# A change to a kernel

A Trainium2 kernel in raw Bass. Each change is traced through the code before it is run; then its result is given, and at the end why.

## The inputs

The reference program's inputs, by name, type and shape:

~~~text
dense_ctx: float32 [2048, 16]
ids: int32 [2048, 40]
tbl_0: float32 [1000, 32]
tbl_1: float32 [12500, 32]
tbl_2: float32 [1250, 32]
tbl_3: float32 [1250, 32]
tbl_4: float32 [12500, 32]
tbl_5: float32 [125000, 32]
tbl_6: float32 [125000, 32]
tbl_7: float32 [125000, 32]
tbl_8: float32 [12500, 32]
tbl_9: float32 [1250, 32]
tbl_10: float32 [1000, 32]
tbl_11: float32 [12500, 32]
tbl_12: float32 [12500, 32]
tbl_13: float32 [12500, 32]
tbl_14: float32 [125000, 32]
tbl_15: float32 [125000, 32]
tbl_16: float32 [1250, 32]
tbl_17: float32 [125000, 32]
tbl_18: float32 [12500, 32]
tbl_19: float32 [12500, 32]
tbl_20: float32 [12500, 32]
tbl_21: float32 [12500, 32]
tbl_22: float32 [1250, 32]
tbl_23: float32 [1250, 32]
tbl_24: float32 [1000, 32]
tbl_25: float32 [12500, 32]
tbl_26: float32 [12500, 32]
tbl_27: float32 [1250, 32]
tbl_28: float32 [1250, 32]
tbl_29: float32 [12500, 32]
tbl_30: float32 [1000, 32]
tbl_31: float32 [12500, 32]
tbl_32: float32 [12500, 32]
tbl_33: float32 [12500, 32]
tbl_34: float32 [1000, 32]
tbl_35: float32 [12500, 32]
tbl_36: float32 [1250, 32]
tbl_37: float32 [1250, 32]
tbl_38: float32 [1000, 32]
tbl_39: float32 [1000, 32]
W_top1: float32 [796, 512]
b_top1: float32 [512]
W_top2: float32 [512, 256]
b_top2: float32 [256]
W_top3: float32 [256, 1]
L0_rec_bilinear_matrices: float32 [780, 32, 32]
~~~

## The kernel

This version passes the check below.

~~~python
import numpy as np
import concourse.bass as bass
import concourse.mybir as mybir
from contextlib import ExitStack
F32 = mybir.dt.float32
F16 = mybir.dt.float16
BF16 = mybir.dt.bfloat16
I32 = mybir.dt.int32
ALU = mybir.AluOpType
ACT = mybir.ActivationFunctionType
P = 128
FIELDS, DIM = 40, 32
BATCH, DENSE = 2048, 16
H1, H2 = 512, 256
CF = P // DIM
CHUNKS = FIELDS // CF
PAIRS = FIELDS * (FIELDS - 1) // 2
ROWS = [256, 512, 512, 512, 256]
OFF = [sum(ROWS[:o]) for o in range(len(ROWS))]
BLOCKS = len(ROWS)
NB = max(ROWS)
SUBS = NB // P
assert sum(ROWS) == BATCH
CHUNK_OF_STEP = [CHUNKS - 1 - c for c in range(CHUNKS)]
UNITS = [(a, J) for a in CHUNK_OF_STEP for J in range(CHUNKS - 1, a - 1, -1)]
NU = len(UNITS)
FIRST_UNIT = [UNITS.index((a, CHUNKS - 1)) for a in CHUNK_OF_STEP]
UPT = 8
ZT = (NU + UPT - 1) // UPT
DENSE_SLOT = UPT - 1
assert NU % UPT == UPT - 1 and DENSE == CF * CF
def slot_runs():
    runs = []
    for t in range(ZT):
        ks = range(t * UPT, min(NU, (t + 1) * UPT))
        for a in CHUNK_OF_STEP:
            js = [UNITS[k][1] for k in ks if UNITS[k][0] == a]
            if js:
                first = min(k for k in ks if UNITS[k][0] == a) - t * UPT
                runs.append((t, a, min(js), max(js), first))
    return runs
RUNS = slot_runs()
SLOT = {(a, J): slot + J - lo for _, a, lo, hi, slot in RUNS for J in range(lo, hi + 1)}
def rows_of(k):
    a, J = UNITS[k]
    return range(CF - 1) if a == J else range(CF)
def half_rows(ks, h):
    return [r for r in range(2 * h, 2 * h + 2) if any(r in rows_of(k) for k in ks)]
CYCLES, FIRST_CYCLE = [], []
for _o in range(BLOCKS):
    _k = 0
    FIRST_CYCLE.append(len(CYCLES))
    while _k < NU:
        _ks = [_k]
        while (len(_ks) * ROWS[_o] < NB and _ks[-1] + 1 < NU and (_ks[-1] + 1) % UPT
               and UNITS[_ks[-1] + 1][0] == UNITS[_k][0]):
            _ks.append(_ks[-1] + 1)
        CYCLES.append((_o, _ks))
        _k += len(_ks)
G = len(CYCLES)
FIRST_CYCLE.append(G)
CYCLE_OF = {(o, k): g for g, (o, ks) in enumerate(CYCLES) for k in ks}
def pair(i, j):
    return i * (FIELDS - 1) - i * (i - 1) // 2 + (j - i - 1)
W_WIDTH = [P * (CHUNKS - a) for a in CHUNK_OF_STEP]
W_START = [sum(W_WIDTH[:c]) for c in range(CHUNKS)]
W_COLS = sum(W_WIDTH)
W1_LOADS = []
for _t, _a, _lo, _hi, _slot in RUNS:
    for _i in range(CF * _a, CF * _a + CF):
        _j = max(CF * _lo, _i + 1)
        if _j < CF * _hi + CF:
            W1_LOADS.append((_t, DIM * (_i - CF * _a) + CF * _slot + _j - CF * _lo, pair(_i, _j), CF * _hi + CF - _j))
for _r in range(CF):
    W1_LOADS.append((ZT - 1, DIM * _r + CF * DENSE_SLOT, PAIRS + CF * _r, CF))
MLP_LOADS = len(W1_LOADS) + 4
KC, KP = 10, 125
LOOKED = [36, 37, 38, 39, 0, 2, 3]
GROUPS = [(9, [36, 37, 38, 39]), (0, [0, 2, 3])]
VOCAB = {36: 1250, 37: 1250, 38: 1000, 39: 1000, 0: 1000, 2: 1250, 3: 1250}
GATHERED = [[f for f in range(CF) if CF * a + f not in LOOKED] for a in CHUNK_OF_STEP]
GROUP_OF_STEP = {CHUNK_OF_STEP.index(a): q for q, (a, _) in enumerate(GROUPS)}
RINGED = [J for J in CHUNK_OF_STEP if J not in [a for a, _ in GROUPS]]
LOOK_COL = {(o, J): sum(ROWS[:o]) * len(GROUPS) + ROWS[o] * q for o in range(BLOCKS) for q, (J, _) in enumerate(GROUPS)}
MLP_DEPTH = [ZT] * (H1 // P) + [H1 // P] * (H2 // P) + [H2 // P]
RESULTS = len(MLP_DEPTH)
JOBS = [("look", 0, 0)]
MISC_AT = {g: [] for g in range(-1, G)}
def depth(job):
    return KC if job[0] == "look" else MLP_DEPTH[job[2]]
def place(jobs, first, last):
    weight = {job: 3 * NB if job[0] == "look" else 4 * ROWS[job[1]] for job in jobs}
    total = sum(weight[job] * depth(job) for job in jobs)
    done = 0
    for job in jobs:
        JOBS.append(job)
        for i in range(depth(job)):
            MISC_AT[first + done * (last - first) // total].append(job + (i,))
            done += weight[job]
def mlp_jobs(o, js=range(RESULTS)):
    return [("mlp", o, j) for j in js]
place([("look", 0, 1), ("look", 1, 0), ("look", 1, 1), ("look", 2, 0), ("look", 2, 1), ("look", 3, 0)],
      0, FIRST_CYCLE[1] * 3 // 4)
place(mlp_jobs(0, range(4)) + [("look", 3, 1)] + mlp_jobs(0, range(4, RESULTS)) + [("look", 4, 0), ("look", 4, 1)],
      FIRST_CYCLE[1], FIRST_CYCLE[1] + 22)
for _o in range(2, BLOCKS):
    place(mlp_jobs(_o - 1), FIRST_CYCLE[_o], FIRST_CYCLE[_o + 1] - 1)
for _j in range(RESULTS):
    JOBS.append(("mlp", BLOCKS - 1, _j))
JOB = {job: n for n, job in enumerate(JOBS)}
JOB_PARTS = {job: depth(job) for job in JOBS}
LOOK_ORDER = [job[1:] for job in JOBS if job[0] == "look"]
LOOK_PART = {(o, q, k): n * KC + k for n, (o, q) in enumerate(LOOK_ORDER) for k in range(KC)}
assert len(LOOK_ORDER) == len(GROUPS) * BLOCKS
TURN_AT = {g: [] for g in range(-1, G)}
for _o in range(BLOCKS):
    for _c in range(CHUNKS):
        if GATHERED[_c]:
            TURN_AT[max(-1, CYCLE_OF[(_o, FIRST_UNIT[_c])] - (3 if _o else 2))].append((_o, _c))
TURNS = [t for g in range(-1, G) for t in TURN_AT[g]]
TURN = {t: n for n, t in enumerate(TURNS)}
U_SLOTS = 3
U_USERS = []
for _g in range(-1, G):
    if _g + 1 < G:
        U_USERS += [("half", _g + 1, 0), ("half", _g + 1, 1)]
    U_USERS += [("turn",) + t for t in TURN_AT[_g]]
U_USE = {user: n for n, user in enumerate(U_USERS)}
X_SLOTS, R_SLOTS, P_SLOTS, Z_SLOTS, ONES = 10, 12, 6, 10, 4
assert all(sum(m[0] == "look" for m in ms) <= ONES for ms in MISC_AT.values())
def x_slot(o, J):
    return (o * len(RINGED) + RINGED.index(J)) % X_SLOTS
def turned_with(slot, n):
    return sum((ROWS[o] // P) * len(GATHERED[c]) for o, c in TURNS[:n + 1] if TURN[(o, c)] % R_SLOTS == slot)
def dlrm_tower(nc, dense_ctx, ids, tables, W_top1, b_top1, W_top2, b_top2, W_top3, bil, out):
    with ExitStack() as ctx:
        def sb(name, shape, dt=F32):
            return ctx.enter_context(nc.sbuf_tensor(name, shape, dt))
        def ps(name, shape):
            return ctx.enter_context(nc.psum_tensor(name, shape, F32))
        def sem(name):
            return ctx.enter_context(nc.semaphore(name))
        NL = len(LOOKED)
        idx = sb("idx", [P, BATCH // P, FIELDS], I32)
        idx_f = sb("idx_f", [P, BATCH // P, NL])
        idx_wide = [sb(f"idx_wide{q}", [KP, len(fs), NB], F16) for q, (_, fs) in enumerate(GROUPS)]
        row_of = sb("row_of", [P, KC])
        row_of_i = sb("row_of_i", [P, KC], I32)
        tabs = sb("tabs", [P, NL, 3, KC * DIM], BF16)
        ones = sb("ones", [KP, ONES, CF, NB], BF16)
        rows = sb("rows", [P, R_SLOTS, SUBS, CF, DIM])
        x_T = sb("x_T", [P, X_SLOTS, NB])
        x_look = sb("x_look", [P, BATCH * len(GROUPS)])
        W = sb("W", [P, W_COLS])
        prod = sb("prod", [P, P_SLOTS, 2, NB])
        stage = prod[:].rearrange("p s r n -> p (s r n)")[:, 0:NL * KC * DIM].rearrange("p (f n) -> p f n", f=NL)
        rest = prod[:].rearrange("p s r n -> p (s r n)")[:, NL * KC * DIM:2 * NL * KC * DIM].rearrange(
            "p (f n) -> p f n", f=NL)
        z = sb("z", [P, Z_SLOTS, NB])
        W1 = sb("W1", [P, ZT, H1])
        W2 = sb("W2", [P, H1 // P, H2])
        W3 = sb("W3", [P, H2 // P])
        b1 = sb("b1", [P, H1 // P])
        b2 = sb("b2", [P, H2 // P])
        h1 = sb("h1", [P, H1 // P, NB])
        h2 = sb("h2", [P, H2 // P, NB])
        y = sb("y", [1, NB])
        idx_T = h1[:].rearrange("p m n -> p (m n)")[0:NL, :].bitcast(F16)[:, 0:BATCH]
        dense = sb("dense", [P, SUBS, CF, DIM])
        ident = sb("ident", [P, P])
        select = sb("select", [P, 2 * DIM - CF])
        idx_rows = nc.dram_tensor("idx_rows", (NL, BATCH), F16).ap()
        U = ps("U", [P, 2 * U_SLOTS, NB])
        bank_z = ps("bank_z", [P, NB])
        misc = ps("misc", [P, NB])
        ids_loaded = sem("ids_loaded")
        W_zeroed, stage_zeroed, W1_zeroed = sem("W_zeroed"), sem("stage_zeroed"), sem("W1_zeroed")
        dense_zeroed, select_zeroed, constants = sem("dense_zeroed"), sem("select_zeroed"), sem("constants")
        ident_made, row_of_made = sem("ident_made"), sem("row_of_made")
        tabs_landed = [sem(f"tabs_landed{q}") for q in range(len(GROUPS))]
        hi_split, rest_made, mid_split, mid_rest_made, low_split = (
            sem("hi_split"), sem("rest_made"), sem("mid_split"), sem("mid_rest_made"), sem("low_split"))
        idx_f_made, idx_T_full, idx_T_made = sem("idx_f_made"), sem("idx_T_full"), sem("idx_T_made")
        idx_stored = sem("idx_stored")
        wide_landed = [sem(f"wide_landed{q}") for q in range(len(GROUPS))]
        row_of_f_made = sem("row_of_f_made")
        ones_made, ones_used = sem("ones_made"), sem("ones_used")
        gathered = [sem(f"gathered{s}") for s in range(R_SLOTS)]
        turned, turn_kept = sem("turned"), sem("turn_kept")
        W_landed = [sem(f"W_landed{c}") for c in range(CHUNKS)]
        mlp_loaded = sem("mlp_loaded")
        U_made, multiplied, summed = sem("U_made"), sem("multiplied"), sem("summed")
        z_kept, z_read = sem("z_kept"), sem("z_read")
        mlp_full, misc_kept = sem("mlp_full"), sem("misc_kept")
        y_stored = sem("y_stored")
        dense_loaded = sem("dense_loaded")
        block = ctx.enter_context(nc.Block())
        def group_cols(q):
            at = LOOKED.index(GROUPS[q][1][0])
            return slice(at, at + len(GROUPS[q][1]))
        def last_use(n):
            o, i = divmod(n, len(RINGED))
            return 2 * (CYCLE_OF[(o, UNITS.index((0, RINGED[i])))] + 1)
        def x_of(o, J):
            if J in RINGED:
                return x_T[:, x_slot(o, J), 0:ROWS[o]]
            return x_look[:, LOOK_COL[(o, J)]:LOOK_COL[(o, J)] + ROWS[o]]
        @block.sync
        def _(sp):
            sp.dma_start(idx[:], ids.rearrange("(t p) f -> p t f", p=P)).then_inc(ids_loaded, 16)
            def load_W(c):
                for r in range(CF):
                    i = CF * CHUNK_OF_STEP[c] + r
                    if i < FIELDS - 1:
                        sp.dma_start(W[r * DIM:(r + 1) * DIM, W_START[c] + (r + 1) * DIM:W_START[c] + W_WIDTH[c]
                                       ].rearrange("d (j e) -> d j e", e=DIM),
                                     bil[pair(i, i + 1):pair(i, FIELDS - 1) + 1].rearrange("j d e -> d j e")
                                     ).then_inc(W_landed[c], 16)
            def load_tabs(q):
                for f in GROUPS[q][1]:
                    sp.dma_start(stage[0:VOCAB[f] // KC, LOOKED.index(f), :],
                                 tables[f].rearrange("(p k) d -> p (k d)", k=KC)).then_inc(tabs_landed[q], 16)
            def load_wide(o, q):
                if o:
                    sp.wait_ge(ones_made, (LOOK_ORDER.index((o - 1, q)) + 1) * KC)
                sp.dma_start(idx_wide[q][:, :, 0:ROWS[o]],
                             idx_rows[group_cols(q), OFF[o]:OFF[o] + ROWS[o]].partition_broadcast(KP)
                             ).then_inc(wide_landed[q], 16)
            def load_dense(o):
                if o:
                    sp.wait_ge(summed, FIRST_CYCLE[o])
                for t in range(ROWS[o] // P):
                    sp.dma_start(dense[:, t, :, CF * DENSE_SLOT:],
                                 dense_ctx[OFF[o] + t * P:OFF[o] + t * P + P, :].rearrange("p (r s) -> p r s", s=CF)
                                 ).then_inc(dense_loaded, 16)
            def store_y(o):
                sp.wait_ge(misc_kept, JOB[("mlp", o, RESULTS - 1)] + 1)
                sp.dma_start(out[OFF[o]:OFF[o] + ROWS[o], :].rearrange("n o -> o n"), y[0:1, 0:ROWS[o]]
                             ).then_inc(y_stored, 16)
            sp.wait_ge(stage_zeroed, 1)
            load_tabs(0)
            sp.wait_ge(W_zeroed, 1)
            load_W(0)
            load_W(1)
            sp.wait_ge(idx_T_made, 1)
            sp.dma_start(idx_rows[:, :], idx_T).then_inc(idx_stored, 16)
            load_W(2)
            sp.wait_ge(idx_stored, 16)
            load_wide(0, 0)
            load_wide(0, 1)
            load_W(3)
            load_tabs(1)
            sp.wait_ge(dense_zeroed, 1)
            load_dense(0)
            load_wide(1, 0)
            for c in range(4, 6):
                load_W(c)
            load_wide(1, 1)
            for c in range(6, 8):
                load_W(c)
            load_wide(2, 0)
            for c in range(8, CHUNKS):
                load_W(c)
            sp.wait_ge(W1_zeroed, 1)
            for t, row, at, n in W1_LOADS:
                sp.dma_start(W1[row:row + n, t, :], W_top1[at:at + n, :]).then_inc(mlp_loaded, 16)
            load_wide(2, 1)
            sp.dma_start(W2[:], W_top2.rearrange("(m p) n -> p m n", p=P)).then_inc(mlp_loaded, 16)
            with nc.allow_non_contiguous_dma(reason="biases and output column, a few values"):
                sp.dma_start(W3[:], W_top3.rearrange("(m p) o -> p (m o)", p=P)).then_inc(mlp_loaded, 16)
                sp.dma_start(b1[:], b_top1.rearrange("(m p) -> p m", p=P)).then_inc(mlp_loaded, 16)
                sp.dma_start(b2[:], b_top2.rearrange("(m p) -> p m", p=P)).then_inc(mlp_loaded, 16)
            for o in range(3, BLOCKS):
                load_wide(o, 0)
                load_wide(o, 1)
            for o in range(1, BLOCKS):
                load_dense(o)
                store_y(o - 1)
            store_y(BLOCKS - 1)
            sp.wait_ge(y_stored, 16 * BLOCKS)
        @block.gpsimd
        def _(pool):
            nc.gpsimd.memset(ident[:], 0.0).then_inc(ident_made, 1)
            nc.gpsimd.iota(row_of_i[:], pattern=[[1, KC]], base=0, channel_multiplier=KC).then_inc(row_of_made, 1)
            pool.wait_ge(ident_made, 1)
            nc.gpsimd.affine_select(out=ident[:], in_=ident[:], compare_op=ALU.not_equal, fill=1.0, base=0,
                                    pattern=[[-1, P]], channel_multiplier=1).then_inc(ident_made, 1)
            pool.wait_ge(ids_loaded, 16)
            for n, (o, c) in enumerate(TURNS):
                if n >= R_SLOTS:
                    pool.wait_ge(turned, n - R_SLOTS + 1)
                for f in GATHERED[c]:
                    field = CF * CHUNK_OF_STEP[c] + f
                    for t in range(ROWS[o] // P):
                        nc.gpsimd.indirect_dma_start(
                            out=rows[:, n % R_SLOTS, t, f, :], out_offset=None, in_=tables[field][:, :],
                            in_offset=bass.IndirectOffsetOnAxis(
                                ap=idx[:, OFF[o] // P + t, field:field + 1], axis=0),
                        ).then_inc(gathered[n % R_SLOTS], 16)
        @block.scalar
        def _(act):
            def split_tabs(q):
                cols = group_cols(q)
                act.wait_ge(tabs_landed[q], 16 * len(GROUPS[q][1]))
                nc.scalar.activation(tabs[:, cols, 0, :], stage[:, cols, :], ACT.Copy).then_inc(hi_split, 1)
                act.wait_ge(rest_made, q + 1)
                nc.scalar.activation(tabs[:, cols, 1, :], rest[:, cols, :], ACT.Copy).then_inc(mid_split, 1)
            def keep_z(o, t):
                act.wait_ge(summed, CYCLE_OF[(o, min(NU, t * UPT + UPT) - 1)] + 1)
                at = o * ZT + t
                if at >= Z_SLOTS:
                    earlier, part = divmod(at - Z_SLOTS, ZT)
                    if part < ZT - 1:
                        act.wait_ge(z_read, earlier * (ZT - 1) + part + 1)
                    else:
                        act.wait_ge(mlp_full, earlier * RESULTS + H1 // P)
                nc.scalar.activation(z[:, at % Z_SLOTS, 0:ROWS[o]], bank_z[:, 0:ROWS[o]], ACT.Copy
                                     ).then_inc(z_kept, 1)
            def keep_turn(o, c):
                n, N = TURN[(o, c)], ROWS[o]
                at = 2 * (U_USE[("turn", o, c)] % U_SLOTS)
                J = CHUNK_OF_STEP[c]
                if J in RINGED and o * len(RINGED) + RINGED.index(J) >= X_SLOTS:
                    act.wait_ge(multiplied, last_use(o * len(RINGED) + RINGED.index(J) - X_SLOTS))
                act.wait_ge(turned, n + 1)
                lo, hi = DIM * GATHERED[c][0], DIM * GATHERED[c][-1] + DIM
                nc.scalar.activation(x_of(o, J)[lo:hi, :], U[lo:hi, at, 0:N], ACT.Copy).then_inc(turn_kept, 1)
            def keep_look(o, q):
                N, (J, fs) = ROWS[o], GROUPS[q]
                act.wait_ge(ones_used, LOOK_PART[(o, q, KC - 1)] + 1)
                if q == 1:
                    nc.scalar.activation(x_of(o, J)[0:DIM, :], misc[0:DIM, 0:N], ACT.Copy)
                    last = nc.scalar.activation(x_of(o, J)[2 * DIM:, :], misc[2 * DIM:, 0:N], ACT.Copy)
                else:
                    last = nc.scalar.activation(x_of(o, J), misc[:, 0:N], ACT.Copy)
                last.then_inc(misc_kept, 1)
            def keep_mlp(o, j, bank):
                N = ROWS[o]
                act.wait_ge(mlp_full, o * RESULTS + j + 1)
                if j < H1 // P:
                    done = nc.scalar.activation(h1[:, j, 0:N], bank[:, 0:N], ACT.Relu, bias=b1[:, j:j + 1])
                elif j < RESULTS - 1:
                    m = j - H1 // P
                    done = nc.scalar.activation(h2[:, m, 0:N], bank[:, 0:N], ACT.Relu, bias=b2[:, m:m + 1])
                else:
                    if o:
                        act.wait_ge(y_stored, o * 16)
                    done = nc.scalar.activation(y[0:1, 0:N], bank[0:1, 0:N], ACT.Copy)
                done.then_inc(misc_kept, 1)
            act.wait_ge(idx_T_full, 1)
            nc.scalar.activation(idx_T, U[0:NL, 0:BATCH // NB, :].rearrange("p b n -> p (b n)"), ACT.Copy
                                 ).then_inc(idx_T_made, 1)
            split_tabs(0)
            keep_look(0, 0)
            split_tabs(1)
            for g in range(-1, G + 1):
                if g >= 1:
                    o, ks = CYCLES[g - 1]
                    if ks[-1] % UPT == UPT - 1 or ks[-1] == NU - 1:
                        keep_z(o, ks[-1] // UPT)
                if g == G:
                    break
                for kind, o, j, i in MISC_AT[g]:
                    if i == JOB_PARTS[(kind, o, j)] - 1:
                        if kind == "look":
                            keep_look(o, j)
                        else:
                            keep_mlp(o, j, misc)
                for o, c in TURN_AT[g]:
                    keep_turn(o, c)
            for j in range(RESULTS):
                keep_mlp(BLOCKS - 1, j, misc if j == 0 else U[:, j - 1, :])
        @block.vector
        def _(dve):
            nc.vector.memset(stage[:], 0.0).then_inc(stage_zeroed, 1)
            for c in range(CHUNKS):
                zero = nc.vector.memset(W[:, W_START[c]:W_START[c] + P], 0.0)
            zero.then_inc(W_zeroed, 1)
            dve.wait_ge(ids_loaded, 16)
            nc.vector.tensor_copy(idx_f[:, :, 0:4], idx[:, :, 36:40])
            nc.vector.tensor_copy(idx_f[:, :, 4:5], idx[:, :, 0:1])
            nc.vector.tensor_copy(idx_f[:, :, 5:7], idx[:, :, 2:4]).then_inc(idx_f_made, 1)
            dve.wait_ge(row_of_made, 1)
            nc.vector.tensor_copy(row_of[:], row_of_i[:]).then_inc(row_of_f_made, 1)
            nc.vector.memset(dense[:], 0.0).then_inc(dense_zeroed, 1)
            nc.vector.memset(select[:], 0.0).then_inc(select_zeroed, 1)
            dve.wait_ge(select_zeroed, 1)
            for s in range(CF):
                at = CF * (UPT - 1) + s
                last = nc.vector.memset(select[s * DIM:(s + 1) * DIM, at:at + 1], 1.0)
            last.then_inc(constants, 1)
            def split_tabs(q):
                cols = group_cols(q)
                dve.wait_ge(hi_split, q + 1)
                nc.vector.tensor_tensor(rest[:, cols, :], stage[:, cols, :], tabs[:, cols, 0, :], ALU.subtract
                                        ).then_inc(rest_made, 1)
                dve.wait_ge(mid_split, q + 1)
                nc.vector.tensor_tensor(tabs[:, cols, 2, :], rest[:, cols, :], tabs[:, cols, 1, :], ALU.subtract
                                        ).then_inc(low_split, 1)
            def one_hot(o, q, k):
                N, fs = ROWS[o], GROUPS[q][1]
                n = LOOK_PART[(o, q, k)]
                if k == 0:
                    dve.wait_ge(wide_landed[q], 16 * (o + 1))
                if n >= ONES:
                    dve.wait_ge(ones_used, n - ONES + 1)
                nc.vector.tensor_scalar(ones[:, n % ONES, 0:len(fs), 0:N], idx_wide[q][:, :, 0:N],
                                        row_of[0:KP, k:k + 1], None, ALU.is_equal).then_inc(ones_made, 1)
            def multiply(g, h):
                o, ks = CYCLES[g]
                N, R = ROWS[o], len(half_rows(ks, h))
                at = 2 * (U_USE[("half", g, h)] % U_SLOTS)
                if 2 * g + h >= P_SLOTS:
                    dve.wait_ge(summed, (2 * g + h - P_SLOTS) // 2 + 1)
                dve.wait_ge(U_made, 2 * g + h + 1)
                Js = [UNITS[k][1] for k in ks]
                m = 0
                while m < len(ks):
                    n = 1
                    while (m + n < len(ks) and Js[m] in RINGED and Js[m + n] in RINGED
                           and x_slot(o, Js[m + n]) == x_slot(o, Js[m]) + n):
                        n += 1
                    if n > 1:
                        xs = x_T[:, x_slot(o, Js[m]):x_slot(o, Js[m]) + n, 0:N]
                    else:
                        xs = x_of(o, Js[m]).unsqueeze(1)
                    last = nc.vector.tensor_tensor(
                        prod[:, (2 * g + h) % P_SLOTS, 0:R, m * N:(m + n) * N].rearrange("p r (m n) -> p r m n", m=n),
                        U[:, at:at + R, m * N:(m + n) * N].rearrange("p r (m n) -> p r m n", m=n),
                        xs.unsqueeze(1).to_broadcast([P, R, n, N]), ALU.mult)
                    m += n
                last.then_inc(multiplied, 1)
            split_tabs(0)
            dve.wait_ge(row_of_f_made, 1)
            for k in range(KC):
                one_hot(0, 0, k)
            nc.vector.memset(W1[:], 0.0).then_inc(W1_zeroed, 1)
            split_tabs(1)
            dve.wait_ge(low_split, len(GROUPS))
            for g in range(-1, G):
                if g >= 0:
                    multiply(g, 0)
                    multiply(g, 1)
                for kind, o, q, k in MISC_AT.get(g + 1, []):
                    if kind == "look":
                        one_hot(o, q, k)
        @block.tensor
        def _(pe):
            def look(o, q, k):
                N, (J, fs) = ROWS[o], GROUPS[q]
                n, job = LOOK_PART[(o, q, k)], JOB[("look", o, q)]
                if k == 0 and job:
                    pe.wait_ge(misc_kept, job)
                if o == 0 and k == 0:
                    pe.wait_ge(low_split, q + 1)
                pe.wait_ge(ones_made, n + 1)
                for part in range(3):
                    for s, field in enumerate(fs):
                        f = field - CF * J
                        last = nc.tensor.matmul(misc[f * DIM:(f + 1) * DIM, 0:N],
                                                tabs[0:KP, LOOKED.index(field), part, k * DIM:(k + 1) * DIM],
                                                ones[:, n % ONES, s, 0:N],
                                                start=(k == 0 and part == 0), stop=(k == KC - 1 and part == 2),
                                                skip_group_check=True)
                last.then_inc(ones_used, 1)
            def wait_U(user):
                n = U_USE[user]
                if n >= U_SLOTS:
                    prior = U_USERS[n - U_SLOTS]
                    if prior[0] == "half":
                        pe.wait_ge(multiplied, 2 * prior[1] + prior[2] + 1)
                    else:
                        pe.wait_ge(turn_kept, TURN[prior[1:]] + 1)
                return 2 * (n % U_SLOTS)
            def turn(o, c):
                n = TURN[(o, c)]
                at = wait_U(("turn", o, c))
                pe.wait_ge(gathered[n % R_SLOTS], 16 * turned_with(n % R_SLOTS, n))
                for t in range(ROWS[o] // P):
                    for f in GATHERED[c]:
                        last = nc.tensor.matmul(U[f * DIM:(f + 1) * DIM, at, t * P:(t + 1) * P],
                                                rows[:, n % R_SLOTS, t, f, :], ident[:], start=True, stop=True,
                                                skip_group_check=True)
                last.then_inc(turned, 1)
            def project(g):
                o, ks = CYCLES[g]
                N, a = ROWS[o], UNITS[ks[0]][0]
                c = CHUNK_OF_STEP.index(a)
                if ks[0] == FIRST_UNIT[c]:
                    if GATHERED[c]:
                        pe.wait_ge(turn_kept, TURN[(o, c)] + 1)
                    if c in GROUP_OF_STEP:
                        pe.wait_ge(misc_kept, JOB[("look", o, GROUP_OF_STEP[c])] + 1)
                    if o == 0:
                        pe.wait_ge(W_landed[c], 16 * (CF if c else CF - 1))
                first = wait_U(("half", g, 0))
                second = wait_U(("half", g, 1))
                for h, at in enumerate((first, second)):
                    for m, k in enumerate(ks):
                        at_W = W_START[c] + (UNITS[k][1] - a) * P
                        for r in half_rows(ks, h):
                            last = nc.tensor.matmul(U[:, at + r % 2, m * N:(m + 1) * N],
                                                    W[r * DIM:(r + 1) * DIM, at_W:at_W + P],
                                                    x_of(o, a)[r * DIM:(r + 1) * DIM, :],
                                                    start=True, stop=True, skip_group_check=True)
                    last.then_inc(U_made, 1)
            def sum_up(g):
                o, ks = CYCLES[g]
                N, t = ROWS[o], ks[0] // UPT
                if ks[0] % UPT == 0 and g:
                    pe.wait_ge(z_kept, o * ZT + t)
                pe.wait_ge(multiplied, 2 * g + 2)
                for m, k in enumerate(ks):
                    slot = SLOT[UNITS[k]]
                    sel = select[:, CF * (UPT - 1 - slot):CF * (UPT - 1 - slot) + DIM]
                    for r in rows_of(k):
                        users = [q for q in range(t * UPT, min(NU, t * UPT + UPT)) if r in rows_of(q)]
                        last = nc.tensor.matmul(bank_z[r * DIM:(r + 1) * DIM, 0:N], sel,
                                                prod[:, (2 * g + r // 2) % P_SLOTS, r % 2, m * N:(m + 1) * N],
                                                start=(k == users[0]), stop=(k == users[-1] and t < ZT - 1),
                                                skip_group_check=True)
                if ks[-1] == NU - 1:
                    pe.wait_ge(dense_loaded, 16 * sum(ROWS[:o + 1]) // P)
                    for h in range(N // P):
                        for r in range(CF):
                            last = nc.tensor.matmul(bank_z[r * DIM:(r + 1) * DIM, h * P:(h + 1) * P],
                                                    dense[:, h, r, :], ident[:], start=False, stop=True,
                                                    skip_group_check=True)
                last.then_inc(summed, 1)
            def mlp(o, j, t, bank):
                N, depth = ROWS[o], MLP_DEPTH[j]
                if o == 0 and j == 0 and t == 0:
                    pe.wait_ge(mlp_loaded, 16 * MLP_LOADS)
                if j == 0:
                    pe.wait_ge(z_kept, o * ZT + t + 1)
                for q in range(CF if j < RESULTS - 1 else 1):
                    if j < H1 // P:
                        lhs = W1[:, t, j * P + q * DIM:j * P + (q + 1) * DIM]
                        rhs = z[:, (o * ZT + t) % Z_SLOTS, 0:N]
                    elif j < RESULTS - 1:
                        m = j - H1 // P
                        lhs = W2[:, t, m * P + q * DIM:m * P + (q + 1) * DIM]
                        rhs = h1[:, t, 0:N]
                    else:
                        lhs, rhs = W3[:, t:t + 1], h2[:, t, 0:N]
                    res = bank[q * DIM:(q + 1) * DIM, 0:N] if j < RESULTS - 1 else bank[0:1, 0:N]
                    last = nc.tensor.matmul(res, lhs, rhs, start=(t == 0), stop=(t == depth - 1),
                                            skip_group_check=True)
                if t == depth - 1:
                    last.then_inc(mlp_full, 1)
                elif j == H1 // P - 1:
                    last.then_inc(z_read, 1)
            pe.wait_ge(ident_made, 2)
            pe.wait_ge(idx_f_made, 1)
            for t in range(BATCH // P):
                last = nc.tensor.matmul(U[0:NL, t // SUBS, t % SUBS * P:(t % SUBS + 1) * P], idx_f[:, t, :], ident[:],
                                        start=True, stop=True, skip_group_check=True)
            last.then_inc(idx_T_full, 1)
            for k in range(KC):
                look(0, 0, k)
            pe.wait_ge(constants, 1)
            for g in range(-1, G):
                if g + 1 < G:
                    project(g + 1)
                if g >= 1:
                    sum_up(g - 1)
                for kind, o, j, i in MISC_AT[g]:
                    if kind == "look":
                        look(o, j, i)
                    else:
                        if i == 0:
                            pe.wait_ge(misc_kept, JOB[(kind, o, j)])
                        mlp(o, j, i, misc)
                for o, c in TURN_AT[g]:
                    turn(o, c)
            sum_up(G - 1)
            o, n = BLOCKS - 1, JOB[("mlp", BLOCKS - 1, 0)]
            pe.wait_ge(misc_kept, n)
            for t in range(ZT):
                for j in range(H1 // P):
                    mlp(o, j, t, misc if j == 0 else U[:, j - 1, :])
            for t in range(H1 // P):
                pe.wait_ge(misc_kept, n + t + 1)
                for j in (4, 5):
                    mlp(o, j, t, U[:, j - 1, :])
            for t in range(H2 // P):
                pe.wait_ge(misc_kept, n + 4 + t + 1)
                mlp(o, 6, t, U[:, 5, :])
def kernel(**inputs):
    import concourse.bacc as bacc
    from concourse.bass_utils import run_bass_kernel_spmd
    nc = bacc.Bacc("TRN2", target_bir_lowering=False, num_devices=1)
    arrays, args = {}, {}
    for name, value in inputs.items():
        a = np.ascontiguousarray(value)
        arrays["in_" + name] = a
        args[name] = nc.dram_tensor("in_" + name, a.shape, mybir.dt.from_np(a.dtype), kind="ExternalInput").ap()
    out = nc.dram_tensor("out_y", (BATCH, 1), F32, kind="ExternalOutput").ap()
    dlrm_tower(nc, args["dense_ctx"], args["ids"], [args[f"tbl_{f}"] for f in range(FIELDS)], args["W_top1"],
               args["b_top1"], args["W_top2"], args["b_top2"], args["W_top3"], args["L0_rec_bilinear_matrices"], out)
    r = run_bass_kernel_spmd(nc, [arrays], core_ids=[0])
    return r.results[0]["out_y"]
~~~

## The check

Each version is built for the chip and then run in the instruction-level simulator with its race detector on. The run must end, and the outputs must be finite and agree with the reference within bounds. A version can fail by a data race, a semaphore race, a deadlock, NaN or inf, wrong values, a read of memory that it has not written, or a refusal by the build. The simulator fills memory that was never written with NaN and refuses most reads of bytes that still belong to an earlier tile.

## Change 1, to the kernel above

~~~diff
--- before.py
+++ after.py
@@ -142,7 +142,8 @@
             return ctx.enter_context(nc.semaphore(name))
         NL = len(LOOKED)
         idx = sb("idx", [P, BATCH // P, FIELDS], I32)
-        idx_f = sb("idx_f", [P, BATCH // P, NL])
+        idx_h = sb("idx_h", [P, BATCH // P, NL], F16)
+        ident_h = sb("ident_h", [P, P], F16)
         idx_wide = [sb(f"idx_wide{q}", [KP, len(fs), NB], F16) for q, (_, fs) in enumerate(GROUPS)]
         row_of = sb("row_of", [P, KC])
         row_of_i = sb("row_of_i", [P, KC], I32)
@@ -180,7 +181,8 @@
         tabs_landed = [sem(f"tabs_landed{q}") for q in range(len(GROUPS))]
         hi_split, rest_made, mid_split, mid_rest_made, low_split = (
             sem("hi_split"), sem("rest_made"), sem("mid_split"), sem("mid_rest_made"), sem("low_split"))
-        idx_f_made, idx_T_full, idx_T_made = sem("idx_f_made"), sem("idx_T_full"), sem("idx_T_made")
+        idx_h_made, idx_T_full, idx_T_made = sem("idx_h_made"), sem("idx_T_full"), sem("idx_T_made")
+        ident_h_made, wide_full, wide_made = sem("ident_h_made"), sem("wide_full"), sem("wide_made")
         idx_stored = sem("idx_stored")
         wide_landed = [sem(f"wide_landed{q}") for q in range(len(GROUPS))]
         row_of_f_made = sem("row_of_f_made")
@@ -198,6 +200,8 @@
         def group_cols(q):
             at = LOOKED.index(GROUPS[q][1][0])
             return slice(at, at + len(GROUPS[q][1]))
+        def tab_cols(h):
+            return slice(h * KC // 2 * DIM, (h + 1) * KC // 2 * DIM)
         def last_use(n):
             o, i = divmod(n, len(RINGED))
             return 2 * (CYCLE_OF[(o, UNITS.index((0, RINGED[i])))] + 1)
@@ -216,10 +220,9 @@
                                        ].rearrange("d (j e) -> d j e", e=DIM),
                                      bil[pair(i, i + 1):pair(i, FIELDS - 1) + 1].rearrange("j d e -> d j e")
                                      ).then_inc(W_landed[c], 16)
-            def load_tabs(q):
-                for f in GROUPS[q][1]:
-                    sp.dma_start(stage[0:VOCAB[f] // KC, LOOKED.index(f), :],
-                                 tables[f].rearrange("(p k) d -> p (k d)", k=KC)).then_inc(tabs_landed[q], 16)
+            def load_tab(q, f):
+                sp.dma_start(stage[0:VOCAB[f] // KC, LOOKED.index(f), :],
+                             tables[f].rearrange("(p k) d -> p (k d)", k=KC)).then_inc(tabs_landed[q], 16)
             def load_wide(o, q):
                 if o:
                     sp.wait_ge(ones_made, (LOOK_ORDER.index((o - 1, q)) + 1) * KC)
@@ -237,22 +240,23 @@
                 sp.wait_ge(misc_kept, JOB[("mlp", o, RESULTS - 1)] + 1)
                 sp.dma_start(out[OFF[o]:OFF[o] + ROWS[o], :].rearrange("n o -> o n"), y[0:1, 0:ROWS[o]]
                              ).then_inc(y_stored, 16)
+            load_tab(0, 36)
+            load_tab(0, 37)
             sp.wait_ge(stage_zeroed, 1)
-            load_tabs(0)
+            load_tab(0, 38)
+            load_tab(0, 39)
             sp.wait_ge(W_zeroed, 1)
             load_W(0)
             load_W(1)
-            sp.wait_ge(idx_T_made, 1)
-            sp.dma_start(idx_rows[:, :], idx_T).then_inc(idx_stored, 16)
+            for f in GROUPS[1][1]:
+                load_tab(1, f)
             load_W(2)
+            load_W(3)
             sp.wait_ge(idx_stored, 16)
-            load_wide(0, 0)
             load_wide(0, 1)
-            load_W(3)
-            load_tabs(1)
+            load_wide(1, 0)
             sp.wait_ge(dense_zeroed, 1)
             load_dense(0)
-            load_wide(1, 0)
             for c in range(4, 6):
                 load_W(c)
             load_wide(1, 1)
@@ -300,11 +304,15 @@
         @block.scalar
         def _(act):
             def split_tabs(q):
-                cols = group_cols(q)
+                fs = group_cols(q)
                 act.wait_ge(tabs_landed[q], 16 * len(GROUPS[q][1]))
-                nc.scalar.activation(tabs[:, cols, 0, :], stage[:, cols, :], ACT.Copy).then_inc(hi_split, 1)
-                act.wait_ge(rest_made, q + 1)
-                nc.scalar.activation(tabs[:, cols, 1, :], rest[:, cols, :], ACT.Copy).then_inc(mid_split, 1)
+                for h in range(2):
+                    nc.scalar.activation(tabs[0:KP, fs, 0, tab_cols(h)], stage[0:KP, fs, tab_cols(h)], ACT.Copy
+                                         ).then_inc(hi_split, 1)
+                for h in range(2):
+                    act.wait_ge(rest_made, 2 * q + h + 1)
+                    nc.scalar.activation(tabs[0:KP, fs, 1, tab_cols(h)], rest[0:KP, fs, tab_cols(h)], ACT.Copy
+                                         ).then_inc(mid_split, 1)
             def keep_z(o, t):
                 act.wait_ge(summed, CYCLE_OF[(o, min(NU, t * UPT + UPT) - 1)] + 1)
                 at = o * ZT + t
@@ -347,10 +355,16 @@
                         act.wait_ge(y_stored, o * 16)
                     done = nc.scalar.activation(y[0:1, 0:N], bank[0:1, 0:N], ACT.Copy)
                 done.then_inc(misc_kept, 1)
+            act.wait_ge(wide_full, 1)
+            nc.scalar.activation(idx_wide[0][:, :, 0:ROWS[0]].rearrange("p (b s) n -> p b s n", s=2),
+                                 U[0:KP, 4:6, :].rearrange("p b (s n) -> p b s n", s=2), ACT.Copy
+                                 ).then_inc(wide_made, 1)
+            split_tabs(0)
             act.wait_ge(idx_T_full, 1)
             nc.scalar.activation(idx_T, U[0:NL, 0:BATCH // NB, :].rearrange("p b n -> p (b n)"), ACT.Copy
                                  ).then_inc(idx_T_made, 1)
-            split_tabs(0)
+            act.wait_ge(idx_T_made, 1)
+            act.dma_start(idx_rows[:, :], idx_T).then_inc(idx_stored, 16)
             keep_look(0, 0)
             split_tabs(1)
             for g in range(-1, G + 1):
@@ -372,36 +386,36 @@
                 keep_mlp(BLOCKS - 1, j, misc if j == 0 else U[:, j - 1, :])
         @block.vector
         def _(dve):
-            nc.vector.memset(stage[:], 0.0).then_inc(stage_zeroed, 1)
+            nc.vector.memset(stage[3 * DIM:, 2:5, :], 0.0).then_inc(stage_zeroed, 1)
             for c in range(CHUNKS):
                 zero = nc.vector.memset(W[:, W_START[c]:W_START[c] + P], 0.0)
             zero.then_inc(W_zeroed, 1)
-            dve.wait_ge(ids_loaded, 16)
-            nc.vector.tensor_copy(idx_f[:, :, 0:4], idx[:, :, 36:40])
-            nc.vector.tensor_copy(idx_f[:, :, 4:5], idx[:, :, 0:1])
-            nc.vector.tensor_copy(idx_f[:, :, 5:7], idx[:, :, 2:4]).then_inc(idx_f_made, 1)
+            dve.wait_ge(ident_made, 2)
+            nc.vector.tensor_copy(ident_h[:], ident[:]).then_inc(ident_h_made, 1)
             dve.wait_ge(row_of_made, 1)
             nc.vector.tensor_copy(row_of[:], row_of_i[:]).then_inc(row_of_f_made, 1)
-            nc.vector.memset(dense[:], 0.0).then_inc(dense_zeroed, 1)
-            nc.vector.memset(select[:], 0.0).then_inc(select_zeroed, 1)
-            dve.wait_ge(select_zeroed, 1)
-            for s in range(CF):
-                at = CF * (UPT - 1) + s
-                last = nc.vector.memset(select[s * DIM:(s + 1) * DIM, at:at + 1], 1.0)
-            last.then_inc(constants, 1)
+            dve.wait_ge(ids_loaded, 16)
+            nc.vector.tensor_copy(idx_h[:, :, 0:4], idx[:, :, 36:40])
+            nc.vector.tensor_copy(idx_h[:, :, 4:5], idx[:, :, 0:1])
+            nc.vector.tensor_copy(idx_h[:, :, 5:7], idx[:, :, 2:4]).then_inc(idx_h_made, 1)
             def split_tabs(q):
-                cols = group_cols(q)
-                dve.wait_ge(hi_split, q + 1)
-                nc.vector.tensor_tensor(rest[:, cols, :], stage[:, cols, :], tabs[:, cols, 0, :], ALU.subtract
-                                        ).then_inc(rest_made, 1)
-                dve.wait_ge(mid_split, q + 1)
-                nc.vector.tensor_tensor(tabs[:, cols, 2, :], rest[:, cols, :], tabs[:, cols, 1, :], ALU.subtract
-                                        ).then_inc(low_split, 1)
+                fs = group_cols(q)
+                for h in range(2):
+                    dve.wait_ge(hi_split, 2 * q + h + 1)
+                    nc.vector.tensor_tensor(rest[0:KP, fs, tab_cols(h)], stage[0:KP, fs, tab_cols(h)],
+                                            tabs[0:KP, fs, 0, tab_cols(h)], ALU.subtract).then_inc(rest_made, 1)
+                for h in range(2):
+                    dve.wait_ge(mid_split, 2 * q + h + 1)
+                    nc.vector.tensor_tensor(tabs[0:KP, fs, 2, tab_cols(h)], rest[0:KP, fs, tab_cols(h)],
+                                            tabs[0:KP, fs, 1, tab_cols(h)], ALU.subtract).then_inc(low_split, 1)
             def one_hot(o, q, k):
                 N, fs = ROWS[o], GROUPS[q][1]
                 n = LOOK_PART[(o, q, k)]
                 if k == 0:
-                    dve.wait_ge(wide_landed[q], 16 * (o + 1))
+                    if o == 0 and q == 0:
+                        dve.wait_ge(wide_made, 1)
+                    else:
+                        dve.wait_ge(wide_landed[q], 16 * (o + q))
                 if n >= ONES:
                     dve.wait_ge(ones_used, n - ONES + 1)
                 nc.vector.tensor_scalar(ones[:, n % ONES, 0:len(fs), 0:N], idx_wide[q][:, :, 0:N],
@@ -430,13 +444,22 @@
                         xs.unsqueeze(1).to_broadcast([P, R, n, N]), ALU.mult)
                     m += n
                 last.then_inc(multiplied, 1)
+            dve.wait_ge(row_of_f_made, 1)
+            for k in range(ONES):
+                one_hot(0, 0, k)
             split_tabs(0)
-            dve.wait_ge(row_of_f_made, 1)
-            for k in range(KC):
+            for k in range(ONES, KC):
                 one_hot(0, 0, k)
+            nc.vector.memset(select[:], 0.0).then_inc(select_zeroed, 1)
+            dve.wait_ge(select_zeroed, 1)
+            for s in range(CF):
+                at = CF * (UPT - 1) + s
+                last = nc.vector.memset(select[s * DIM:(s + 1) * DIM, at:at + 1], 1.0)
+            last.then_inc(constants, 1)
+            split_tabs(1)
+            nc.vector.memset(dense[:], 0.0).then_inc(dense_zeroed, 1)
             nc.vector.memset(W1[:], 0.0).then_inc(W1_zeroed, 1)
-            split_tabs(1)
-            dve.wait_ge(low_split, len(GROUPS))
+            dve.wait_ge(low_split, 2 * len(GROUPS))
             for g in range(-1, G):
                 if g >= 0:
                     multiply(g, 0)
@@ -451,8 +474,8 @@
                 n, job = LOOK_PART[(o, q, k)], JOB[("look", o, q)]
                 if k == 0 and job:
                     pe.wait_ge(misc_kept, job)
-                if o == 0 and k == 0:
-                    pe.wait_ge(low_split, q + 1)
+                if o == 0 and k % (KC // 2) == 0:
+                    pe.wait_ge(low_split, 2 * q + k // (KC // 2) + 1)
                 pe.wait_ge(ones_made, n + 1)
                 for part in range(3):
                     for s, field in enumerate(fs):
@@ -550,10 +573,16 @@
                     last.then_inc(mlp_full, 1)
                 elif j == H1 // P - 1:
                     last.then_inc(z_read, 1)
-            pe.wait_ge(ident_made, 2)
-            pe.wait_ge(idx_f_made, 1)
+            pe.wait_ge(ident_h_made, 1)
+            pe.wait_ge(idx_h_made, 1)
+            for s in range(CF):
+                for t in range(ROWS[0] // P):
+                    last = nc.tensor.matmul(U[0:KP, 4 + s // 2, (s % 2 * (ROWS[0] // P) + t) * P:][:, 0:P],
+                                            idx_h[:, t, s:s + 1].to_broadcast([P, KP]), ident_h[:],
+                                            start=True, stop=True, skip_group_check=True)
+            last.then_inc(wide_full, 1)
             for t in range(BATCH // P):
-                last = nc.tensor.matmul(U[0:NL, t // SUBS, t % SUBS * P:(t % SUBS + 1) * P], idx_f[:, t, :], ident[:],
+                last = nc.tensor.matmul(U[0:NL, t // SUBS, t % SUBS * P:(t % SUBS + 1) * P], idx_h[:, t, :], ident_h[:],
                                         start=True, stop=True, skip_group_check=True)
             last.then_inc(idx_T_full, 1)
             for k in range(KC):
~~~

### Trace

1. Hunks in order.
 - `idx_f` (F32) becomes `idx_h` (F16); `ident_h` F16 is added.
 - Semaphores `idx_h_made`, `ident_h_made`, `wide_full`, `wide_made` appear.
 - `tab_cols(h)` halves the 320 table columns.
 - SP: tables load one by one, 36 and 37 before `stage_zeroed`; group 1 loads earlier; the `idx_rows` store and `load_wide(0, 0)` leave SP; `load_wide(1, 0)` moves ahead of `load_dense(0)`.
 - ACT: the split runs by halves on 0:KP; a new copy goes from U banks 4:6 to `idx_wide[0]`; `split_tabs(0)` precedes the `idx_T` copy; ACT issues the store.
 - DVE: smaller stage memset, `ident_h` copy, reordered memsets, four one-hots before `split_tabs(0)`, new `wide_landed` counts, final `low_split` wait of 4.
 - PE: `low_split` waits per half; eight broadcast matmuls into U banks 4 and 5; F16 transposes.

2. Space. In bytes per partition: idx 2560, idx_h 224, ident_h 256, idx_wide 7168, row_of pair 80, tabs 13440, ones 16384, rows 24576, x_T 20480, x_look 16384, W 28160, prod 24576, z 20480, W1 14336, W2 4096, W3/b1/b2 32, h1 8192, h2 4096, y 2048, dense 2048, ident 512, select 240. The sum is 210368. The Trainium skill's SBUF page gives about 208 KiB usable on trn2, or 212992. The change adds 32 bytes, and over 2,000 remain.

3. Is any stage byte read unwritten? The memset covers partitions 96..127 of fields 2, 3, 4 of `LOOKED`, which are 38, 39 and 0, each with 1000 rows, so 100 partitions. Loads fill 0..99, the memset leaves 100..127 zero. Fields 36, 37, 2 and 3 have 1250 rows, so their loads fill 0..124. Every split reads `0:KP`, which is 0..124. Partitions 125..127 of the fully loaded fields stay unwritten and unread, since `look` also takes `tabs[0:KP, ...]`. The start at 96 is a quadrant start.

4. Does an early load race with the memset? Loads of 36 and 37 write fields 0 and 1; the memset writes fields 2..4. Loads of 38, 39 and later 0 follow `sp.wait_ge(stage_zeroed, 1)`. `tabs_landed[0]` is still awaited at 64, the full count of four DMAs, and `tabs_landed[1]` at 48.

5. Split halves. `tab_cols(0)` is 0:160 and `tab_cols(1)` is 160:320, since `10 // 2 * 32` is 160. For q=0 the `hi_split`, `rest_made`, `mid_split` and `low_split` values are 1, 2; for q=1 they are 3, 4. DVE waits `2 * q + h + 1`, matching. PE at k=0 waits 1 and at k=5 waits 2; for q=1, 3 and 4. Column slices of k=0..4 lie in 0:160. DVE's low subtract reads its own `rest`; `mid_split` was raised after ACT waited `rest_made`, so that write is ordered. `prod` first gets products after `low_split` 4, when stage and rest have all been read.

6. New matmuls. The stationary operand is `idx_h[:, t, s:s+1]` broadcast to [128, 125], moving `ident_h` [128, 128], both F16. The result at (p, n) is idx_h[n, t, s] for every p. For s=0, t=0 the output is bank 4, columns 0:128; s=1, t=1 is bank 4, 384:512; s=3, t=1 is bank 5, 384:512. Nothing crosses a 2 KiB bank, and U has six banks. Each matmul has start and stop set and columns of its own; the PSUM page says a start clears bits in the bank but not data, and none of these groups is continued. A step-0 stationary pattern keeps the partition in dim 0; the TensorE page's column-step range for fast weight load includes 0, and 125 columns does not trigger it.

7. Values. Ids are below 1250, integers exact in F16. The copy reads U[0:125, 4:6, 512] as b, s, n with n=256, and writes fields 2b+s, columns 0:256 of `idx_wide[0]`. Field s of bank 4+s//2, half s%2, is just that. The column order of `idx_h` is 36..39, then 0, 2, 3, as `LOOKED`.

8. `wide_landed` counts. Queue 0 now has no DMA for o=0, so o=1 must see 16: `16 * (o + q)` gives 16. Queue 1 at o=0 gives 16, at o=4 gives 80, five DMAs. `load_wide(1, 0)` overwrites `idx_wide[0]` after `ones_made` 10, so after all ten one-hots, which followed `wide_made`. No overwrite race.

9. Could PE overwrite U before ACT has read `idx_T`? Formerly the `idx_T` copy preceded `split_tabs(0)`, so `low_split` implied it. Now `low_split` 1 and 2 can come with the copy still pending. Up to there PE writes only `misc`. The first U write afterwards is project(0): step 0 is chunk 9, `GATHERED[0]` is empty, and `c in GROUP_OF_STEP` holds, so PE runs `pe.wait_ge(misc_kept, JOB[("look", o, GROUP_OF_STEP[c])] + 1)`, value 1. That comes from `keep_look(0, 0)`, behind `act.wait_ge(idx_T_made, 1)`. Banks 0..3 are safe. Banks 4 and 5 were read before `wide_made`, which DVE's one-hots awaited before PE's looks. While ACT reads 4 and 5, PE writes 0..3, so no bank collision.

10. The store. ACT waits `idx_T_made` itself before `act.dma_start`, so issue order is not relied on. SP waits `idx_stored` 16, then loads `idx_wide[1]`. The later `h1` writes over the `idx_T` bytes follow a long chain from `wide_landed[1]` through the one-hots and PE looks to the MLP jobs.

11. Is there a cycle? DVE: memsets, ident_h, idx_h, then one-hots 0..3 wait `wide_made`, which needs PE's eight matmuls only. Then `split_tabs(0)` meets ACT's, whose tables SP issued without the `idx_stored` wait. One-hot 4 waits `ones_used` 1, from look k=0 with `low_split` 1. Look k=5 needs `low_split` 2, already made before one-hot 4. One-hot 9 leads to `keep_look(0, 0)`, then ACT's `split_tabs(1)`; its tables were issued before `idx_stored`. `dense_zeroed` follows, releasing SP for W chunks 4 on. SP's `ones_made` 10 wait is met before that. `constants` is raised before DVE's `split_tabs(1)`, so PE passes to project(0). Nothing closes on itself.

12. Neighbours. `row_of` is written on DVE and its semaphore awaited before the first one-hot. `select` memsets keep their wait. PE's wait on `ident_made` went, but `ident_h_made` follows `dve.wait_ge(ident_made, 2)`, covering later `ident` reads. `W1_zeroed` still precedes the W1 loads.

13. The riskiest new access is project(0) writing U bank 0 after the `idx_T` copy moved behind `split_tabs(0)`; the `misc_kept` wait of value 1 closes it. What remains is some doubt over the builder's view of the broadcast stationary operand. No fault was found, so the forecast is a pass.

Verdict before the run: it passes the check (chance of passing: 88 in 100).

### Result

The version passed the check. It also gave the right result on a Trainium2 chip.

## Why change 1 passed

A near version read memory that it had not written, or went out of bounds:

~~~text
RuntimeError: Attempt to read data for sbuf tensor prod (id: 19) accessed memory that's partially uninitialized
~~~

From that version to this one:

~~~diff
--- before.py
+++ after.py
@@ -308,9 +308,9 @@
                 act.wait_ge(tabs_landed[q], 16 * len(GROUPS[q][1]))
                 for h in range(2):
-                    nc.scalar.activation(tabs[:, fs, 0, tab_cols(h)], stage[:, fs, tab_cols(h)], ACT.Copy
+                    nc.scalar.activation(tabs[0:KP, fs, 0, tab_cols(h)], stage[0:KP, fs, tab_cols(h)], ACT.Copy
                                          ).then_inc(hi_split, 1)
                 for h in range(2):
                     act.wait_ge(rest_made, 2 * q + h + 1)
-                    nc.scalar.activation(tabs[:, fs, 1, tab_cols(h)], rest[:, fs, tab_cols(h)], ACT.Copy
+                    nc.scalar.activation(tabs[0:KP, fs, 1, tab_cols(h)], rest[0:KP, fs, tab_cols(h)], ACT.Copy
                                          ).then_inc(mid_split, 1)
             def keep_z(o, t):
@@ -403,10 +403,10 @@
                 for h in range(2):
                     dve.wait_ge(hi_split, 2 * q + h + 1)
-                    nc.vector.tensor_tensor(rest[:, fs, tab_cols(h)], stage[:, fs, tab_cols(h)],
-                                            tabs[:, fs, 0, tab_cols(h)], ALU.subtract).then_inc(rest_made, 1)
+                    nc.vector.tensor_tensor(rest[0:KP, fs, tab_cols(h)], stage[0:KP, fs, tab_cols(h)],
+                                            tabs[0:KP, fs, 0, tab_cols(h)], ALU.subtract).then_inc(rest_made, 1)
                 for h in range(2):
                     dve.wait_ge(mid_split, 2 * q + h + 1)
-                    nc.vector.tensor_tensor(tabs[:, fs, 2, tab_cols(h)], rest[:, fs, tab_cols(h)],
-                                            tabs[:, fs, 1, tab_cols(h)], ALU.subtract).then_inc(low_split, 1)
+                    nc.vector.tensor_tensor(tabs[0:KP, fs, 2, tab_cols(h)], rest[0:KP, fs, tab_cols(h)],
+                                            tabs[0:KP, fs, 1, tab_cols(h)], ALU.subtract).then_inc(low_split, 1)
             def one_hot(o, q, k):
                 N, fs = ROWS[o], GROUPS[q][1]
~~~

The easiest place to break was the narrowed clear. `nc.vector.memset(stage[3 * DIM:, 2:5, :], 0.0)` now zeroes only partitions 96..127 of the three 1000-row tables (38, 39 and 0). The 1250-row tables 36, 37, 2 and 3 get bytes only from their loads, and `stage[0:VOCAB[f] // KC, ...]` with KC = 10 ends at partition 124. Partitions 125..127 of those fields are never written before the split.

The line that keeps this right is `stage[0:KP, fs, tab_cols(h)]` with KP = 125, together with the same bound on the `rest` and `tabs` operands. `look` also takes only `tabs[0:KP, ...]`, so nothing downstream needs the other three rows.

The near version read `stage[:, fs, tab_cols(h)]`. `stage` is a view of `prod`, the tensor its message names as "partially uninitialized". The message names no instruction; likely it is the first ACT copy for group 0, on fields 36 and 37. The same full-height reads stood in the original kernel, where `nc.vector.memset(stage[:], 0.0)` protected them. The deciding rule is the stated check, that unwritten memory may as a rule not be read; the extents come from the code.

The trace in hindsight. The forecast was right. Step 3 decided it: it set the 0..124 extent of the loads against the `0:KP` reads and left 125..127 "unwritten and unread", which is exactly the boundary the near version crossed.

The recount gives 210368 bytes, over 2,000 spare, and `wide_landed` waits of 16 for queue 0 at o=1 and 80 for queue 1 at o=4.

Step 13 ranked the U bank 0 write as riskiest; its closing `misc_kept` wait holds, but the near run failed at step 3's place instead. Step 13's open doubt about the broadcast stationary operand is settled by the build, the simulator and the correct result on the chip. No step rested on left-out lines.

To carry over. When a change narrows a memset, compare the partitions that the memset and each load still write, table by table, with the partition bound of every later read, including reads through a view of another tensor.
